# Graph convolution layer, then masked multi-head attention layer, float32

A Trainium2 kernel in Tile, and a series of changes to it. Each change is traced through the code, then its result is given.

The kernel works through 32 groups of two batch entries. Layer 0 normalises, multiplies by the adjacency and the weight, and leaves `X1` and `HT` in DRAM; layer 1 then forms queries, keys and values, scores, exponentials, attention and the output projection. Weight products use a seven-product scheme whose generators `project` and `project2` yield after each of their steps. `after` enters delayed work and `tick` issues what is due, sorted by due tick and then by order of entry, so the Python order fixes the order of issue, and semaphores are derived from the recorded reads and writes. The eight PSUM banks are handed out by `bank` and returned by `give`, while SBUF tiles of one tag share the slots that `bufs` gives, the pool's unless the tile call names its own.

## The inputs

The reference program's inputs, by name, type and shape:

~~~text
x: float32 [64, 256, 512]
adj: float32 [256, 256]
L0_gnn_weight: float32 [512, 512]
L0_gnn_bias: float32 [512]
L1_gnn_Wq: float32 [512, 512]
L1_gnn_bq: float32 [512]
L1_gnn_Wk: float32 [512, 512]
L1_gnn_bk: float32 [512]
L1_gnn_Wv: float32 [512, 512]
L1_gnn_bv: float32 [512]
L1_gnn_Wo: float32 [512, 512]
L1_gnn_bo: float32 [512]
~~~

## The kernel

This version passes the check below.

~~~python
from contextlib import ExitStack
import concourse.bass as bass
import concourse.tile as tile
from concourse import mybir
from concourse.masks import make_identity
from concourse._compat import with_exitstack
F32 = mybir.dt.float32
I32 = mybir.dt.int32
AF = mybir.ActivationFunctionType
ALU = mybir.AluOpType
AX = mybir.AxisListType
P = 128
EPS = 1e-5
SCALE = 1.0 / 8.0
MASKED = -1000000000.0
BOUND = 1.0e22
def load_weight(nc, pool, w, name):
    t = pool.tile([P, w.shape[0] // P, w.shape[1]], F32, name=name)
    nc.sync.dma_start(t, w.rearrange("(c p) o -> p c o", p=P))
    return t
def load_row(queue, pool, b, name):
    t = pool.tile([P, b.shape[0]], F32, name=name)
    queue.dma_start(t, bass.AP(tensor=b.tensor, offset=b.offset, ap=[[0, P], [1, b.shape[0]]]))
    return t
def load_column(nc, pool, b, name):
    t = pool.tile([P, b.shape[0] // P], F32, name=name)
    nc.sync.dma_start(t, b.rearrange("(c p) -> p c", p=P))
    return t
def moments(nc, pool, mv, t, src, name):
    st = pool.tile([P, nc.vector.BN_STATS_DIM], F32, tag="st", name=f"st_{name}_{t}")
    nc.vector.bn_stats(st, src)
    nc.vector.bn_aggr(mv[:, t, :], st)
def norm_scales(nc, pool, mhalf, mv, name):
    n = mv.shape[1]
    rs = pool.tile([P, n], F32, tag="rs", name=f"rs_{name}")
    nb = pool.tile([P, n], F32, tag="nb", name=f"nb_{name}")
    nc.vector.tensor_scalar(rs, mv[:, :, 1], EPS, None, op0=ALU.add)
    nc.vector.tensor_scalar(nb, mv[:, :, 0], -1.0, None, op0=ALU.mult)
    nc.gpsimd.tensor_tensor(rs, rs, mhalf[:, :n], op=ALU.pow)
    nc.gpsimd.tensor_tensor(nb, nb, rs, op=ALU.mult)
    return rs, nb
def general_path(tc, x, adj, w0, b0, wq, bq, wk, bk, wv, bv, wo, bo, out):
    nc = tc.nc
    B, N, D = x.shape
    H, HD = 8, D // 8
    DC, NT, HP = D // P, N // P, H // 2
    with ExitStack() as ctx:
        const = ctx.enter_context(tc.tile_pool(name="g_const", bufs=1))
        act = ctx.enter_context(tc.tile_pool(name="g_act", bufs=1))
        att = ctx.enter_context(tc.tile_pool(name="g_att", bufs=2))
        small = ctx.enter_context(tc.tile_pool(name="g_small", bufs=2))
        psum = ctx.enter_context(tc.tile_pool(name="g_psum", bufs=1, space=bass.MemoryType.PSUM))
        adj_sb = const.tile([P, NT, N], F32, name="g_adj")
        nc.sync.dma_start(adj_sb, adj.rearrange("(t p) m -> p t m", p=P))
        w0_sb = load_weight(nc, const, w0, "g_w0")
        wq_sb = load_weight(nc, const, wq, "g_wq")
        wk_sb = load_weight(nc, const, wk, "g_wk")
        wv_sb = load_weight(nc, const, wv, "g_wv")
        wo_sb = load_weight(nc, const, wo, "g_wo")
        b0_r = load_row(nc.sync, const, b0, "g_b0")
        bv_r = load_row(nc.sync, const, bv, "g_bv")
        bo_r = load_row(nc.sync, const, bo, "g_bo")
        bq_c = load_column(nc, const, bq, "g_bq")
        bk_c = load_column(nc, const, bk, "g_bk")
        ident = const.tile([P, P], F32, name="g_ident")
        make_identity(nc, ident)
        mhalf = const.tile([P, NT], F32, name="g_mhalf")
        nc.vector.memset(mhalf, -0.5)
        adjT = const.tile([P, NT, N], F32, name="g_adjT")
        pa = psum.tile([P, NT, N], F32, tag="mm", name="g_pa", bufs=2)
        for k in range(NT):
            for t in range(NT):
                nc.tensor.transpose(pa[:, k, t * P:(t + 1) * P], adj_sb[:, t, k * P:(k + 1) * P], ident)
        nc.vector.tensor_copy(adjT, pa)
        mask = const.tile([P, NT, N], F32, name="g_mask")
        nc.vector.tensor_scalar(mask, adj_sb, -1.0, 1.0, op0=ALU.mult, op1=ALU.add)
        nc.vector.tensor_scalar(mask, mask, MASKED, None, op0=ALU.mult)
        mask_b = mask.rearrange("p t m -> p (t m)")[:, None, :].to_broadcast([P, 2, NT * N])
        def body(i):
            xt = act.tile([P, NT, D], F32, name="g_xt")
            nc.sync.dma_start(xt, x[bass.ds(i, 1)].rearrange("b (t p) d -> p (b t) d", p=P))
            mv = small.tile([P, NT, 2], F32, name="g_mv0")
            for t in range(NT):
                moments(nc, small, mv, t, xt[:, t, :], "g0")
            rs, nb = norm_scales(nc, small, mhalf, mv, "g0")
            h = act.tile([P, NT, D], F32, name="g_h")
            for t in range(NT):
                nc.scalar.activation(h[:, t, :], xt[:, t, :], AF.Relu, bias=nb[:, t:t + 1], scale=rs[:, t:t + 1])
            nc.gpsimd.tensor_tensor(xt, xt, b0_r[:, None, :].to_broadcast([P, NT, D]), op=ALU.add)
            yT = act.tile([P, DC, N], F32, name="g_yT")
            for d in range(DC):
                ps = psum.tile([P, N], F32, tag="mm", name=f"g_py{d}", bufs=2)
                for k in range(NT):
                    nc.tensor.matmul(ps, h[:, k, d * P:(d + 1) * P], adjT[:, k, :],
                                     start=(k == 0), stop=(k == NT - 1))
                nc.scalar.copy(yT[:, d, :], ps)
            x1 = act.tile([P, NT, D], F32, name="g_x1")
            mv = small.tile([P, NT, 2], F32, name="g_mv1")
            for t in range(NT):
                ps = psum.tile([P, D], F32, tag="mm", name=f"g_pw{t}", bufs=2)
                for d in range(DC):
                    nc.tensor.matmul(ps, yT[:, d, t * P:(t + 1) * P], w0_sb[:, d, :],
                                     start=(d == 0), stop=(d == DC - 1))
                nc.vector.tensor_tensor(x1[:, t, :], ps, xt[:, t, :], op=ALU.add)
                moments(nc, small, mv, t, x1[:, t, :], "g1")
            rs, nb = norm_scales(nc, small, mhalf, mv, "g1")
            h1T = act.tile([P, DC, N], F32, name="g_h1T")
            for t in range(NT):
                h1 = act.tile([P, D], F32, name="g_h1")
                nc.scalar.activation(h1, x1[:, t, :], AF.Relu, bias=nb[:, t:t + 1], scale=rs[:, t:t + 1])
                ps = psum.tile([P, DC, P], F32, tag="mm", name=f"g_ph{t}", bufs=2)
                for d in range(DC):
                    nc.tensor.transpose(ps[:, d, :], h1[:, d * P:(d + 1) * P], ident)
                nc.vector.tensor_copy(h1T[:, :, t * P:(t + 1) * P], ps)
            nc.gpsimd.tensor_tensor(x1, x1, bo_r[:, None, :].to_broadcast([P, NT, D]), op=ALU.add)
            qk = []
            for w, bias, n in ((wq_sb, bq_c, "q"), (wk_sb, bk_c, "k")):
                o = act.tile([P, HP, N], F32, name=f"g_{n}T")
                for m in range(HP):
                    ps = psum.tile([P, N], F32, tag="mm", name=f"g_p{n}{m}", bufs=2)
                    for d in range(DC):
                        nc.tensor.matmul(ps, w[:, d, m * P:(m + 1) * P], h1T[:, d, :],
                                         start=(d == 0), stop=(d == DC - 1))
                    nc.scalar.activation(o[:, m, :], ps, AF.Identity, bias=bias[:, m:m + 1])
                qk.append(o)
            v = act.tile([P, NT, D], F32, name="g_v")
            for t in range(NT):
                ps = psum.tile([P, D], F32, tag="mm", name=f"g_pv{t}", bufs=2)
                for d in range(DC):
                    nc.tensor.matmul(ps, h1T[:, d, t * P:(t + 1) * P], wv_sb[:, d, :],
                                     start=(d == 0), stop=(d == DC - 1))
                nc.vector.tensor_tensor(v[:, t, :], ps, bv_r, op=ALU.add)
            oT = act.tile([P, HP, N], F32, name="g_oT")
            for hp in range(HP):
                ps = psum.tile([P, 2, NT * N], F32, tag="sc", name=f"g_sc{hp}")
                for t in range(NT):
                    for j in range(2):
                        nc.tensor.matmul(ps[:, j, t * N:(t + 1) * N],
                                         qk[0][j * HD:(j + 1) * HD, hp, t * P:(t + 1) * P],
                                         qk[1][j * HD:(j + 1) * HD, hp, :], start=True, stop=True)
                a = att.tile([P, 2 * NT, N], F32, tag="a", name=f"g_a{hp}")
                nc.vector.scalar_tensor_tensor(a.rearrange("p (j t) m -> p j (t m)", j=2), ps, SCALE, mask_b,
                                               op0=ALU.mult, op1=ALU.add)
                nmax = small.tile([P, 2 * NT], F32, name="g_nmax")
                nc.vector.tensor_reduce(nmax, a, AX.X, ALU.max, negate=True)
                den = small.tile([P, 2 * NT], F32, name="g_den")
                for i4 in range(2 * NT):
                    nc.scalar.activation(a[:, i4, :], a[:, i4, :], AF.Exp, bias=nmax[:, i4:i4 + 1],
                                         accum_out=den[:, i4:i4 + 1])
                rden = small.tile([P, 2 * NT], F32, name="g_rden")
                nc.vector.reciprocal(rden, den)
                for i4 in range(2 * NT):
                    nc.gpsimd.tensor_scalar(a[:, i4, :], a[:, i4, :], rden[:, i4:i4 + 1], None, op0=ALU.mult)
                po = psum.tile([P, N], F32, tag="po", name=f"g_po{hp}")
                aT = att.tile([P, 2, NT, N], F32, tag="aT", name=f"g_aT{hp}")
                for j in range(2):
                    ps = psum.tile([P, NT, N], F32, tag="mm", name=f"g_tr{hp}{j}", bufs=2)
                    for k in range(NT):
                        for t in range(NT):
                            nc.tensor.transpose(ps[:, k, t * P:(t + 1) * P],
                                                a[:, j * NT + t, k * P:(k + 1) * P], ident)
                    nc.scalar.copy(aT[:, j], ps)
                    for k in range(NT):
                        nc.tensor.matmul(po[j * HD:(j + 1) * HD, :], v[:, k, (2 * hp + j) * HD:(2 * hp + j + 1) * HD],
                                         aT[:, j, k, :], start=(k == 0), stop=(k == NT - 1))
                nc.vector.tensor_copy(oT[:, hp, :], po)
            for t in range(NT):
                ps = psum.tile([P, D], F32, tag="mm", name=f"g_pp{t}", bufs=2)
                for c in range(HP):
                    nc.tensor.matmul(ps, oT[:, c, t * P:(t + 1) * P], wo_sb[:, c, :],
                                     start=(c == 0), stop=(c == HP - 1))
                nc.vector.tensor_tensor(x1[:, t, :], ps, x1[:, t, :], op=ALU.add)
            nc.sync.dma_start(out[bass.ds(i, 1)].rearrange("b (t p) d -> p (b t) d", p=P), x1)
        with tc.For_i(0, B, 1) as i:
            body(i)
@with_exitstack
def kernel_body(
    ctx: ExitStack,
    tc: tile.TileContext,
    x: bass.AP,
    adj: bass.AP,
    w0: bass.AP,
    b0: bass.AP,
    wq: bass.AP,
    bq: bass.AP,
    wk: bass.AP,
    bk: bass.AP,
    wv: bass.AP,
    bv: bass.AP,
    wo: bass.AP,
    bo: bass.AP,
    out: bass.AP,
):
    nc = tc.nc
    B, N, D = x.shape
    H, HD = 8, D // 8
    DC = D // P
    NT = N // P
    GB = 2
    T = GB * NT
    GN = GB * N
    NG = B // GB
    HQ = 2
    HF = D // 2
    assert (N, D, HD, GN) == (256, 512, 64, 512)
    keep = ctx.enter_context(tc.tile_pool(name="keep", bufs=1))
    stats = keep.tile([P, 2, NG * HQ], F32, name="stats")
    flag = keep.tile([1, 1], I32, name="flag")
    main = ExitStack()
    const = main.enter_context(tc.tile_pool(name="const", bufs=1))
    dram = main.enter_context(tc.tile_pool(name="between", bufs=1, space=bass.MemoryType.DRAM))
    xpool = main.enter_context(tc.tile_pool(name="x", bufs=4))
    act = main.enter_context(tc.tile_pool(name="act", bufs=1))
    tmp = main.enter_context(tc.tile_pool(name="tmp", bufs=3))
    small = main.enter_context(tc.tile_pool(name="small", bufs=4))
    psum = main.enter_context(tc.tile_pool(name="psum", bufs=1, space=bass.MemoryType.PSUM))
    main.enter_context(tc.manual_schedule())
    free_banks, bank_of = list(range(8)), {}
    def bank(shape, name):
        i = free_banks.pop(0)
        t = psum.tile(shape, F32, tag=f"bank{i}", name=name)
        bank_of[id(t)] = (i, t)
        return t
    def give(t):
        free_banks.append(bank_of.pop(id(t))[0])
    clock, later, entered = [0], [], [0]
    def after(delay, fn, *args):
        entered[0] += 1
        later.append((clock[0] + delay, entered[0], fn, args))
    def tick():
        clock[0] += 1
        due = sorted((e for e in later if e[0] <= clock[0]), key=lambda e: e[:2])
        later[:] = [e for e in later if e[0] > clock[0]]
        for _, _, fn, args in due:
            fn(*args)
    X, H0, Q, K, V, OT = {}, {}, {}, {}, {}, {}
    NI = P // 32
    def by_block(dram_k, i):
        return dram_k.rearrange("(i t b) d -> i b t d", i=NI, t=NT)[i]
    def blocks_of(xt, i, k):
        return xt[32 * i:32 * i + 32, k * NT:(k + 1) * NT, :]
    def load(g):
        X[g] = xpool.tile([P, T, D], F32, tag="x", name=f"x_{g}")
        for k in range(GB):
            for i in range(NI):
                nc.sync.dma_start(blocks_of(X[g], i, k), by_block(x[g * GB + k], i))
    def quarter(xt, i, k):
        return xt[:, k * NT:(k + 1) * NT, i * HF:(i + 1) * HF]
    X1 = [dram.tile([GB, N, D], F32, name=f"residual_{g}") for g in range(NG)]
    HT = [dram.tile([P, DC, NI, GB, N // NI], F32, name=f"hidden_{g}") for g in range(NG)]
    load(0)
    adj_r = tmp.tile([P, NT, N], F32, tag="u", name="adj_r")
    for i in range(NI):
        nc.scalar.dma_start(adj_r[32 * i:32 * i + 32], by_block(adj, i))
    b0_r = load_row(nc.scalar, const, b0, "b0_r")
    w0_sb = load_weight(nc, const, w0, "w0_sb")
    ident = const.tile([P, P], F32, name="ident")
    make_identity(nc, ident)
    mhalf = const.tile([P, T], F32, name="mhalf")
    nc.vector.memset(mhalf, -0.5)
    ones = const.tile([P, HD], F32, name="ones")
    nc.vector.memset(ones, 1.0)
    adjT = const.tile([P, NT, N], F32, name="adjT")
    def turn_adjacency():
        adj_p = tmp.tile([P, NT, N], F32, tag="u", name="adj_p")
        for u in range(NT):
            nc.vector.tensor_copy(adj_p[:, u, :].rearrange("p (t i b) -> p i t b", i=NI, t=NT),
                                  adj_r[:, u, :].rearrange("p (i t b) -> p i t b", i=NI, t=NT))
        pa = bank([P, NT, N], "pa")
        for t in range(NT):
            for u in range(NT):
                nc.tensor.transpose(pa[:, t, u * P:(u + 1) * P],
                                    adj_p[:, u, t * P:(t + 1) * P], ident)
        nc.vector.tensor_copy(adjT, pa)
        give(pa)
    maskT = const.tile([P, NT, N], F32, name="maskT")
    maskT_f = maskT.rearrange("p k n -> p (k n)")
    top = const.tile([P, N], F32, name="top")
    top_b = top[:, None, :].to_broadcast([P, 2 * NT, N])
    def masks():
        adj_sb = tmp.tile([P, NT, N], F32, tag="u", name="adj_sb")
        nc.sync.dma_start(adj_sb, adj.rearrange("(t p) m -> p t m", p=P))
        yield
        pm = bank([P, NT, N], "pm")
        for k in range(NT):
            for t in range(NT):
                nc.tensor.transpose(pm[:, k, t * P:(t + 1) * P], adj_sb[:, t, k * P:(k + 1) * P], ident)
        nc.vector.tensor_scalar(maskT, pm, -1.0, 1.0, op0=ALU.mult, op1=ALU.add)
        give(pm)
        yield
        nc.vector.tensor_scalar(maskT, maskT, MASKED, None, op0=ALU.mult)
        yield
        nc.vector.tensor_scalar(adj_sb, adj_sb, -1.0, 1.0, op0=ALU.mult, op1=ALU.add)
        yield
        nc.vector.tensor_scalar(adj_sb, adj_sb, MASKED, None, op0=ALU.mult)
        yield
        rowmax = small.tile([P, NT], F32, tag="rowmax", name="rowmax", bufs=1)
        nc.vector.tensor_reduce(rowmax, adj_sb, AX.X, ALU.max)
        spread = tmp.tile([P, NT, P], F32, tag="u", name="spread")
        nc.vector.tensor_copy(spread, rowmax[:, :, None].to_broadcast([P, NT, P]))
        yield
        pt = bank([P, N], "pt")
        for t in range(NT):
            nc.tensor.transpose(pt[:, t * P:(t + 1) * P], spread[:, t, :], ident)
        nc.vector.tensor_copy(top, pt)
        give(pt)
    L1 = {}
    def load_layer1(n):
        w, bias = {"q": (wq, bq), "k": (wk, bk), "v": (wv, bv), "o": (wo, bo)}[n]
        if n in "qk":
            L1[n] = load_weight(nc, const, w, f"w{n}_sb"), load_column(nc, const, bias, f"b{n}_c")
        elif n == "v":
            L1[n] = load_weight(nc, const, w, "wv_sb"), None
        else:
            bv_c = const.tile([P, DC], F32, name="bv_c")
            wo_sb = const.tile([P, DC, D], F32, name="wo_sb")
            wo_v = w.rearrange("(q h f r) o -> h r q f o", q=HQ, h=4, f=2)
            bv_v = bv.rearrange("(q h f r) -> h r q f", q=HQ, h=4, f=2)
            for h in range(4):
                for q in range(HQ):
                    nc.sync.dma_start(wo_sb[32 * h:32 * h + 32, 2 * q:2 * q + 2, :], wo_v[h, :, q])
                    nc.sync.dma_start(bv_c[32 * h:32 * h + 32, 2 * q:2 * q + 2], bv_v[h, :, q])
            L1[n] = wo_sb, load_row(nc.sync, const, bias, "bo_r"), bv_c
    def out_bias():
        wo_sb, bo_r, bv_c = L1["o"]
        bvb = tmp.tile([P, DC, P], F32, tag="u", name="bvb")
        nc.vector.tensor_copy(bvb, bv_c[:, :, None].to_broadcast([P, DC, P]))
        yield
        ps = bank([P, D], "pbo")
        for d in range(DC):
            nc.tensor.matmul(ps, bvb[:, d, :], wo_sb[:, d, :], start=(d == 0), stop=(d == DC - 1))
        nc.vector.tensor_tensor(bo_r, ps, bo_r, op=ALU.add)
        give(ps)
    W = {}
    def weight_sums(eng, w, n, spread=None):
        def part(i, j):
            return w[:, 2 * j:2 * j + 2, i * HF:(i + 1) * HF]
        s = {m: const.tile([P, 2, HF], F32, name=f"w{n}_{m}") for m in ("s1", "s2", "s4")}
        ops = ((s["s1"], part(1, 0), part(1, 1), ALU.add), (s["s2"], s["s1"], part(0, 0), ALU.subtract),
               (part(1, 0), part(0, 0), part(1, 0), ALU.subtract), (s["s4"], part(0, 1), s["s2"], ALU.subtract))
        for i, (o, p, q, op) in enumerate(ops):
            todo = lambda o=o, p=p, q=q, op=op: eng.tensor_tensor(o, p, q, op=op)
            if spread is None:
                todo()
            else:
                after(spread[i], todo)
        W[n] = dict(s, a11=part(0, 0), a12=part(0, 1), a22=part(1, 1), s3=part(1, 0))
    class Halves:
        def __init__(self, name, tokens, which):
            self.tokens = tokens
            self.t = {n: act.tile([P, 2, N], F32, tag=f"{n}{which}", name=f"{n}_{name}")
                      for n in ("t1", "t2", "t3", "t4")}
        def operand(self, n, c=slice(0, 2)):
            if n[0] == "t":
                return self.t[n][:, c, :]
            j, k = int(n[1]) - 1, int(n[2]) - 1
            return self.tokens[k][:, 2 * j:2 * j + 2, :][:, c, :]
        def sums(self, eng, which=("t1", "t2", "t3", "t4"), c=slice(0, 2)):
            args = {"t1": ("b12", "b11"), "t2": ("b22", "t1"), "t3": ("b22", "b12"), "t4": ("b21", "t2")}
            for n in which:
                p, q = args[n]
                eng.tensor_tensor(self.t[n][:, c, :], self.operand(p, c), self.operand(q, c), op=ALU.subtract)
    def product(ps, s, a, halves, b, by_token, start=True, stop=True):
        for m in range(2):
            for c in range(2):
                w, y = s[a][:, c, :], halves.operand(b, c)
                lhs, rhs = (y[:, m * P:(m + 1) * P], w) if by_token else (w[:, m * P:(m + 1) * P], y)
                nc.tensor.matmul(ps[:, m, :], lhs, rhs, start=(start and m + c == 0), stop=(c == 1),
                                 skip_group_check=True)
    def project(s, halves, by_token, name, place, first, done=None):
        def put(ps, i, k):
            first(place(i, k), ps, i)
        def more(ps, i, k):
            o = place(i, k)
            add(o, ps, o)
        def complete(i, k):
            if done:
                done(i, k)
        pa = bank([P, 2, N], f"{name}a")
        product(pa, s, "a11", halves, "b11", by_token, stop=False)
        put(pa, 0, 0)
        yield
        pc = bank([P, 2, N], f"{name}c")
        product(pc, s, "s3", halves, "t3", by_token, stop=False)
        put(pc, 1, 1)
        yield
        product(pa, s, "s2", halves, "t2", by_token, start=False, stop=False)
        put(pa, 1, 0)
        yield
        pb = bank([P, 2, N], f"{name}b")
        product(pb, s, "a12", halves, "b21", by_token)
        more(pb, 0, 0)
        give(pb)
        complete(0, 0)
        yield
        product(pa, s, "s1", halves, "t1", by_token, start=False, stop=False)
        more(pa, 1, 1)
        complete(1, 1)
        yield
        product(pc, s, "a22", halves, "t4", by_token, start=False)
        more(pc, 1, 0)
        give(pc)
        complete(1, 0)
        yield
        product(pa, s, "s4", halves, "b22", by_token, start=False)
        put(pa, 0, 1)
        give(pa)
        complete(0, 1)
        yield
    ONCE = {"a12": "b21", "a22": "t4", "s4": "b22"}
    FIRST2 = 2
    W2, spare = {}, []
    def block_sums(n):
        todo = []
        for a in ONCE:
            w = W[n][a]
            def part(i, j):
                return w[:, j, i * P:(i + 1) * P]
            s1, s2, s4 = (spare.pop(0) for _ in range(3))
            W2[n, a] = dict(a11=part(0, 0), a12=part(0, 1), a22=part(1, 1), s1=s1, s2=s2, s3=part(1, 0), s4=s4)
            for o, p, q, op in ((s1, part(1, 0), part(1, 1), ALU.add), (s2, s1, part(0, 0), ALU.subtract),
                                (part(1, 0), part(0, 0), part(1, 0), ALU.subtract), (s4, part(0, 1), s2, ALU.subtract)):
                todo.append((nc.gpsimd.tensor_tensor, o, p, q, op))
        return todo
    class Blocks:
        def __init__(self, x, t):
            self.x, self.t = x, t
        def operand(self, n):
            if n[0] == "t":
                return self.t[..., {"t1": 0, "t3": 1, "t2": 2, "t4": 3}[n], :]
            return self.x[..., int(n[1]) - 1, int(n[2]) - 1, :]
        def sums(self, eng):
            t, op = self.t, ALU.subtract
            eng.tensor_tensor(t[..., 0:2, :], self.x[..., :, 1, :], self.x[..., 0, :, :], op=op)
            eng.tensor_tensor(t[..., 2, :], self.operand("b22"), t[..., 0, :], op=op)
            eng.tensor_tensor(t[..., 3, :], self.operand("b21"), t[..., 2, :], op=op)
    def project2(n, halves, blocks, by_token, name, place, first, done=None, add_up=False):
        s = W[n]
        def part(t, i, k):
            m, h = (k, i) if by_token else (i, k)
            t = t if m is None else t[:, m:m + 1, :]
            return t.rearrange("p m (h j) -> p (m h) j", j=P) if h is None else t[:, :, h * P:(h + 1) * P]
        class Inner:
            def __init__(self, a, i, k, own, shared, fresh):
                self.w, self.x, self.own = W2[n, a], blocks[ONCE[a]], own
                self.sum, self.r, self.fresh = shared[:, 0:1, :], shared[:, 1:2, :], fresh
                self.o = place(i, k)
            def mm(self, o, a, b, start=False):
                lhs, rhs = self.w[a], self.x.operand(b)
                if by_token:
                    lhs, rhs = rhs, lhs
                nc.tensor.matmul(o[:, 0, :], lhs, rhs, start=start, stop=True, skip_group_check=True)
            def add(self, src, i, k):
                o = part(self.o, i, k)
                add(o, src.to_broadcast([P, o.shape[1], P]), o)
            def u1(self, start):
                self.mm(self.sum, "a11", "b11", start)
            def only(self, i, k):
                self.mm(part(self.own, i, k), *{(0, 0): ("a12", "b21"), (0, 1): ("s4", "b22"), (1, 0): ("a22", "t4")}[i, k],
                        start=self.fresh)
                self.fresh = False
            def u2(self):
                self.mm(self.sum, "s2", "t2")
            def s3t3(self, start=False):
                self.mm(self.r, "s3", "t3", start)
            def u3(self):
                self.mm(self.sum, "s1", "t1")
        def put(ps, i, k):
            first(place(i, k), ps, i)
        def more(ps, i, k):
            o = place(i, k)
            add(o, ps, o)
        def complete(i, k):
            if done:
                done(i, k)
        pa = bank([P, 2, N], f"{name}a")
        product(pa, s, "a11", halves, "b11", by_token, stop=False)
        put(pa, 0, 0)
        yield
        pc = bank([P, 2, N], f"{name}c")
        product(pc, s, "s3", halves, "t3", by_token, stop=False)
        put(pc, 1, 1)
        yield
        product(pa, s, "s2", halves, "t2", by_token, start=False, stop=False)
        put(pa, 1, 0)
        yield
        pb, px = bank([P, 2, N], f"{name}b"), bank([P, 4, P], f"{name}x")
        p2 = Inner("a12", 0, 0, pb, px[:, 0:2, :], True)
        p4 = Inner("a22", 1, 0, pc, px[:, 2:4, :], False)
        p2.u1(True)
        p2.add(p2.sum, 0, 0)
        for i, k in ((0, 0), (0, 1), (1, 0)):
            p2.only(i, k)
        p4.u1(False)
        p4.add(p4.sum, 0, 0)
        p4.only(0, 0)
        yield
        product(pa, s, "s1", halves, "t1", by_token, start=False, stop=False)
        more(pa, 1, 1)
        complete(1, 1)
        yield
        py = bank([P, 2, P], f"{name}y")
        p3 = Inner("s4", 0, 1, pa, py, False)
        def begin(src, i, k):
            o = part(p3.o, i, k)
            first(o, src, 0, None if by_token else i)
        p3.u1(True)
        if add_up:
            p3.add(p3.sum, 0, 0)
        else:
            begin(p3.sum, 0, 0)
            begin(part(pa, 1, 1), 1, 1)
        p4.only(0, 1)
        p4.only(1, 0)
        for p in (p2, p4):
            p.u2()
            p.add(p.sum, 1, 0)
            p.s3t3()
            p.add(p.r, 1, None)
        yield
        p3.only(1, 0)
        p3.only(0, 0)
        p3.only(0, 1)
        if not add_up:
            begin(part(pa, 1, 0), 1, 0)
            begin(part(pa, 0, 1), 0, 1)
        p3.u2()
        p3.add(p3.sum, 1, 0)
        if add_up:
            more(pa, 0, 1)
        else:
            p3.add(part(pa, 0, 0), 0, 0)
        give(pa)
        for m, n in ((0, N), (1, P)) if add_up else ((slice(0, 3), P),):
            o, u = (t if add_up else t.rearrange("p m (h j) -> p (m h) j", j=P) for t in (place(0, 0), pb))
            add(o[:, m, 0:n], u[:, m, 0:n], o[:, m, 0:n])
        give(pb)
        more(pc, 1, 0)
        give(pc)
        for p in (p2, p4):
            p.u3()
            p.add(p.sum, None, 1)
        give(px)
        complete(0, 0)
        complete(1, 0)
        p3.s3t3()
        p3.add(p3.r, 1, None)
        p3.u3()
        p3.add(p3.sum, None, 1)
        give(py)
        complete(0, 1)
        yield
    def add(o, ps, u):
        nc.vector.tensor_tensor(o, ps, u, op=ALU.add)
    def add_to(o, ps, i):
        add(o, ps, o)
    def ready(g, moments_at, scales_at, relus_at, biases_at, batches=1):
        xt = X[g]
        mv = small.tile([P, T, 2], F32, tag="mv", name=f"mv0_{g}")
        n = T // batches
        h = []
        def scales(i):
            h.append(norm_scales(nc, small, mhalf, mv[:, i * n:(i + 1) * n, :], f"0_{g}_{i}"))
            if i == 0:
                H0[g] = act.tile([P, T, D], F32, tag="h", name=f"h_{g}", bufs=2)
        def relu(t):
            rs, nb = h[t // n]
            nc.scalar.activation(H0[g][:, t, :], xt[:, t, :], AF.Relu,
                                 bias=nb[:, t % n:t % n + 1], scale=rs[:, t % n:t % n + 1])
        def bias(t):
            nc.gpsimd.tensor_tensor(xt[:, t, :], xt[:, t, :], b0_r, op=ALU.add)
        for t in range(T):
            after(moments_at[t], moments, nc, small, mv, t, xt[:, t, :], f"0_{g}")
            if (t + 1) % n == 0:
                after(scales_at[t // n], scales, t // n)
            after(relus_at[t], relu, t)
            after(biases_at[t], bias, t)
    def layer0(g):
        xt, h = X.pop(g), H0.pop(g)
        yT = act.tile([P, DC, GN], F32, tag=f"yT{g % 2}", name=f"yT_{g}")
        halves = Halves(f"y_{g}", [yT[:, :, k * N:(k + 1) * N] for k in range(GB)], g % 2 if g < NG - 1 else 0)
        pss = {}
        def adjacency(d, b):
            if d not in pss:
                pss[d] = bank([P, GN], f"py_{g}_{d}")
            for k in range(NT):
                nc.tensor.matmul(pss[d][:, b * N:(b + 1) * N], h[:, b * NT + k, d * P:(d + 1) * P],
                                 adjT[:, k, :], start=(k == 0), stop=(k == NT - 1))
        if g == 0:
            for d in range(DC):
                adjacency(d, 0)
        for d in range(DC):
            for b in range(1 if g == 0 else 0, GB):
                adjacency(d, b)
            ps = pss.pop(d)
            nc.scalar.copy(yT[:, d, :], ps)
            give(ps)
            halves.sums(nc.gpsimd, ("t1",) if d < 2 else ("t3", "t2"), d % 2)
            if d == 3:
                halves.sums(nc.gpsimd, ("t4",))
            yield
        mv = small.tile([P, T, 2], F32, tag="mv", name=f"mv1_{g}")
        st = [small.tile([P, 2, nc.vector.BN_STATS_DIM], F32, tag="st1", name=f"st1_{g}_{t}", bufs=8) for t in range(T)]
        h1 = act.tile([P, T, D], F32, tag="h1", name=f"h1_{g}")
        r = act.tile([P, DC * NI, GB, NT, 32], F32, tag="r", name=f"r_{g}")
        done = []
        def relu(k, rs, nb):
            for t in range(NT):
                nc.scalar.activation(h1[:, k * NT + t, :], xt[:, k * NT + t, :], AF.Relu,
                                     bias=nb[:, t:t + 1], scale=rs[:, t:t + 1])
        def turn(k):
            for t in range(NT):
                nc.vector.transpose(r[:, :, k, t, :], h1[:, k * NT + t, :].rearrange("p (j b) -> p j b", b=32))
        def leave_residual(k):
            for i in range(NI):
                nc.sync.dma_start(by_block(X1[g][k], i), blocks_of(xt, i, k))
        def leave_hidden():
            dst = HT[g].rearrange("(j f) d i k n -> i f d j (k n)", f=32)
            for i in range(NI):
                nc.sync.dma_start(dst[i], r[32 * i:32 * i + 32].rearrange("p (d j) k t b -> p d j (k t b)", j=NI))
        def finished(i, k):
            o = quarter(xt, i, k)
            for t in range(NT):
                nc.vector.bn_stats(st[k * NT + t][:, i, :], o[:, t, :])
            done.append(k)
            if done.count(k) == 2:
                s = slice(k * NT, (k + 1) * NT)
                for t in range(k * NT, (k + 1) * NT):
                    nc.vector.bn_aggr(mv[:, t, :], st[t])
                rs, nb = norm_scales(nc, small, mhalf, mv[:, s, :], f"1_{g}_{k}")
                wait = 2 if g < NG - 1 else 3
                after(wait, relu, k, rs, nb)
                after(1 if len(done) < 4 else 2, leave_residual, k)
                after(wait + 1, turn, k)
                if len(done) == 4:
                    after(wait + 2, leave_hidden)
        yield from project(W["0"], halves, True, f"w_{g}", lambda i, k: quarter(xt, i, k), add_to, finished)
    H1T, HH, HO = {}, {}, {}
    def load_hidden(g):
        H1T[g] = xpool.tile([P, GB, DC, N], F32, tag="x", name=f"h1T_{g}")
        for k in range(GB):
            nc.sync.dma_start(H1T[g][:, k].rearrange("p d n -> p (d n)").rearrange("p (i n) -> p i n", n=N // NI),
                              HT[g][:, :, :, k, :].rearrange("p d i n -> p (d i) n"))
    def load_residual(g):
        X[g] = xpool.tile([P, T, D], F32, tag="x", name=f"x1_{g}")
        nc.sync.dma_start(X[g], X1[g].rearrange("k (t p) d -> p (k t) d", p=P))
    def hidden_sums(g, *steps):
        HH[g] = Halves(f"h_{g}", [H1T[g][:, k] for k in range(GB)], 0 if g else 1)
        for step, n in zip(steps, ("t3", "t1", "t2", "t4")):
            after(step, HH[g].sums, nc.gpsimd, (n,))
    H2, O2 = {}, {}
    def block_hidden(g, step):
        t = act.tile([P, GB, 4, P], F32, tag="t2", name=f"t2_{g}")
        t4 = act.tile([P, 4, P], F32, tag="t24", name=f"t24_{g}")
        x = H1T[g][:, :, 2:4, :].rearrange("p k c (n j) -> p k c n j", j=P)
        H2[g] = block_sums_of(x, t, HH[g], t4, nc.gpsimd, step)
    def block_outputs(g, eng, step):
        x = OT[g][:, 2:4, :].rearrange("p c (k n j) -> p k c n j", k=GB, j=P)
        if g < NG - 1:
            t4 = act.tile([P, 4, P], F32, tag="t24o", name=f"t24o_{g}")
            t = AS["rest"][:, 2:4, :].rearrange("p k (q j) -> p k q j", j=P)
        else:
            t4 = act.tile([P, 4, P], F32, tag="t24", name=f"t24o_{g}")
            t = act.tile([P, GB, 4, P], F32, tag="t2", name=f"t2o_{g}")
        O2[g] = block_sums_of(x, t, HO[g], t4, eng, step)
    def block_sums_of(x, t, halves, t4, eng, step):
        both = Blocks(x, t)
        last = Blocks(halves.t["t4"].rearrange("p c (n j) -> p c n j", j=P), t4)
        after(step, both.sums, eng)
        after(step + 1, last.sums, eng)
        return {"b21": Blocks(x[:, 0], t[:, 0]), "b22": Blocks(x[:, 1], t[:, 1]), "t4": last}
    def queries_keys(g):
        for n, store in (("q", Q), ("k", K)):
            store[g] = {}
            bias = L1[n][1]
            def first(o, ps, i, m=None):
                for c in range(2) if m is None else (m,):
                    to, src = (o[:, c, :], ps[:, c, :]) if m is None else (o, ps)
                    nc.scalar.activation(to, src, AF.Identity, bias=bias[:, 2 * i + c:2 * i + c + 1])
            def place(i, k):
                if (i, k) not in store[g]:
                    store[g][i, k] = act.tile([P, 2, N], F32, tag=f"{n}{i}{k}", name=f"{n}_{g}_{i}{k}")
                return store[g][i, k]
            if g < FIRST2:
                yield from project(W[n], HH[g], False, f"{n}_{g}", place, first)
            else:
                yield from project2(n, HH[g], H2[g], False, f"{n}_{g}", place, first)
    def values(g):
        v = act.tile([P, HQ, GB, NT, HF], F32, tag="yT0", name=f"v_{g}")
        V[g] = {(i, k): v[:, i, k] for i in range(HQ) for k in range(GB)}
        def first(o, ps, i, m=None):
            nc.scalar.copy(o, ps)
        def place(i, k):
            return V[g][i, k]
        if g < FIRST2:
            yield from project(W["v"], HH.pop(g), True, f"v_{g}", place, first)
        else:
            yield from project2("v", HH.pop(g), H2.pop(g), True, f"v_{g}", place, first)
    def quarter_of(batch, i):
        return batch.rearrange("(t p) d -> p t d", p=P)[:, :, i * HF:(i + 1) * HF]
    def post(g):
        xt = X.pop(g)
        halves = HO.pop(g)
        def place(i, k):
            return quarter(xt, i, k)
        complete = []
        def done(i, k):
            complete.append(k)
            if g == NG - 1:
                nc.sync.dma_start(quarter_of(out[g * GB + k], i), quarter(xt, i, k))
            elif complete.count(k) == 2:
                nc.sync.dma_start(out[g * GB + k].rearrange("(t p) d -> p t d", p=P), xt[:, k * NT:(k + 1) * NT, :])
        if g < FIRST2:
            yield from project(W["o"], halves, True, f"o_{g}", place, add_to, done)
        else:
            yield from project2("o", halves, O2.pop(g), True, f"o_{g}", place, add_to, done, add_up=True)
    A, AS = {}, {}
    def score(g, qd, sum_delay):
        pair = [act.tile([P, GB, 2 * NT, N], F32, tag="h", name=f"a_{g}_{qd}_{c}", bufs=2) for c in range(2)]
        for c in range(2):
            for b in range(GB):
                ps = [bank([P, NT * N], f"sc_{g}_{qd}_{c}{b}_{j}") for j in range(2)]
                q, k = Q[g][qd, b], K[g][qd, b]
                for kt in range(NT):
                    for j in range(2):
                        nc.tensor.matmul(ps[j][:, kt * N:(kt + 1) * N],
                                         k[j * HD:(j + 1) * HD, c, kt * P:(kt + 1) * P],
                                         q[j * HD:(j + 1) * HD, c, :], start=True, stop=True)
                a = A[c, b] = pair[c][:, b]
                for j in range(2):
                    nc.vector.scalar_tensor_tensor(a[:, j * NT:(j + 1) * NT, :].rearrange("p k n -> p (k n)"),
                                                   ps[j], SCALE, maskT_f, op0=ALU.mult, op1=ALU.add)
                    give(ps[j])
                if (g, qd) == (NG - 1, 1) and c + b == 2:
                    after(2, lambda a: nc.vector.tensor_tensor(a, a, top_b, op=ALU.subtract), a)
                else:
                    nc.gpsimd.tensor_tensor(a, a, top_b, op=ALU.subtract)
                after((3, 4, 5, 8 if sum_delay > 3 else 6)[2 * c + b], exponent, a)
                after(sum_delay + 2 * c + b, key_sum, g, qd, c, b)
    def exponent(a):
        nc.scalar.activation(a, a, AF.Exp)
    def key_sum(g, qd, c, b):
        if c + b == 0:
            AS["all"] = act.tile([P, 2, GB, 2, N], F32, tag="h1", name=f"as_{g}_{qd}")
        AS[c, b] = AS["all"][:, c, b]
        a4 = A[c, b].rearrange("p (j k) n -> p j k n", j=2)
        nc.gpsimd.tensor_tensor(AS[c, b], a4[:, :, 0, :], a4[:, :, 1, :], op=ALU.add)
    def attend(g, qd):
        pd = bank([P, GN], f"pden_{g}_{qd}")
        po = [bank([P, GN], f"pav_{g}_{qd}_{f}") for f in range(2)]
        for b in range(GB):
            for h in range(4):
                nc.tensor.matmul(pd[h * 32:(h + 1) * 32, b * N:(b + 1) * N], ones[:, 0:32], AS[h // 2, b][:, h % 2, :],
                                 start=True, stop=True, tile_position=(0, h * 32))
        for b in range(GB):
            v = V[g][qd, b]
            for k in range(NT):
                for f in range(2):
                    for h in range(4):
                        nc.tensor.matmul(po[f][h * 32:(h + 1) * 32, b * N:(b + 1) * N],
                                         v[:, k, h * HD + f * 32:h * HD + f * 32 + 32],
                                         A[h // 2, b][:, (h % 2) * NT + k, :],
                                         start=(k == 0), stop=(k == NT - 1), tile_position=(0, h * 32))
        i = g * HQ + qd
        if i == 0:
            AS["rest"] = act.tile([P, 4, GN], F32, tag="yT1", name="rest")
        den, rden = AS["rest"][:, 0, :], AS["rest"][:, 1, :]
        nc.scalar.activation(den, pd, AF.Identity, accum_out=stats[:, 0, i:i + 1])
        give(pd)
        def invert(c):
            nc.vector.reciprocal(rden[:, c * P:(c + 1) * P], den[:, c * P:(c + 1) * P])
        early = 2 if g >= FIRST2 and (g, qd) != (NG - 1, 1) else 4
        for c in range(early):
            invert(c)
        if qd == 0:
            last = g == NG - 1
            OT[g] = (xpool if last else act).tile([P, DC, GN], F32, tag="x" if last else "r", name=f"oT_{g}")
            HO[g] = Halves(f"o_{g}", [OT[g][:, :, k * N:(k + 1) * N] for k in range(GB)], 0 if last else 1)
        def note():
            nc.scalar.activation(den, rden, AF.Identity, accum_out=stats[:, 1, i:i + 1])
        def divide():
            for c in range(early, 4):
                invert(c)
            for f in range(2):
                nc.vector.tensor_tensor(OT[g][:, 2 * qd + f, :], po[f], rden, op=ALU.mult)
                give(po[f])
            if g < NG - 1:
                after(3, note)
            else:
                note()
            eng = nc.gpsimd if g < NG - 1 else nc.vector
            wait = 5 if g == NG - 2 else 0
            sums = lambda: HO[g].sums(eng, ("t3", "t2", "t4"))
            if qd == 0:
                HO[g].sums(eng, ("t1",))
            else:
                if wait:
                    after(wait, sums)
                else:
                    sums()
                if g >= FIRST2:
                    block_outputs(g, eng, wait + 2)
        after(1, divide)
    def run(gen, steps=99):
        for _ in zip(range(steps), gen):
            tick()
    side = [[] for _ in range(NG)]
    mask_steps, bias_steps = masks(), out_bias()
    STEPS = 11
    for i, n in enumerate("qkvo"):
        side[2 + 2 * i].append((load_layer1, n))
        side[4 + 4 * i].append((lambda n: weight_sums(nc.gpsimd, L1[n][0], n, [2 + STEPS * j for j in range(4)]), n))
    for i in range(2):
        side[13 + i].append((lambda: next(bias_steps, None),))
    for i in range(7):
        side[20 + i].append((lambda: next(mask_steps, None),))
    ready(0, (0, 0, 2, 2), (0, 2), (1, 1, 3, 3), (5, 5, 6, 6), batches=2)
    load(1)
    tick()
    turn_adjacency()
    tick()
    weight_sums(nc.vector, w0_sb, "0", (0, 0, 6, 7))
    load(2)
    tick()
    tick()
    for g in range(NG):
        for fn, *args in side[g]:
            fn(*args)
        if g == 0:
            ready(1, (1, 2, 3, 4), (5,), (6, 7, 8, 9), (7, 8, 9, 10))
            ready(2, (8, 8, 10, 11), (12,), (16, 17, 18, 19), (17, 18, 19, 20))
        elif g + 2 < NG:
            ready(g + 2, (1, 4, 7, 8), (9,), (16, 17, 18, 19), (17, 17, 18, 19))
        if g == NG - 2:
            hidden_sums(0, 1, 2, 16, 16)
        steps = layer0(g)
        run(steps, 4)
        if g + 3 < NG:
            load(g + 3)
        if g == NG - 3:
            load_hidden(0)
        if g == NG - 1:
            load_hidden(1)
            break
        run(steps)
    run(queries_keys(0))
    score(0, 0, 12)
    tick()
    run(steps)
    hidden_sums(1, 1, 2, 6, 7)
    run(values(0))
    for g in range(NG):
        attend(g, 0)
        load_residual(g)
        if g + 2 < NG:
            load_hidden(g + 2)
        score(g, 1, 5 if g < NG - 1 else 3)
        tick()
        for t in range(T):
            after((9 if g < NG - 1 else 4) + t, lambda t, xt: nc.gpsimd.tensor_tensor(xt[:, t, :], xt[:, t, :], L1["o"][1], op=ALU.add), t, X[g])
        if g == 0:
            for n, tag in ((4 * DC, "w0_sb"), (4, "w0_s1"), (4, "w0_s2"), (4, "w0_s4"), (4, "adjT"), (4, "b0_r")):
                t = const.tile([P, n, P], F32, tag=tag, name=f"spare_{tag}")
                spare.extend(t[:, i, :] for i in range(n))
        for n, at in (("q", 7),) if g == 0 else (("k", 1), ("v", 5)) if g == 1 else (("o", 2),) if g == 2 else ():
            for i, work in enumerate(block_sums(n)):
                after(at + i // 3, *work)
        if g + 1 < NG:
            run(queries_keys(g + 1))
        else:
            last = post(g - 1)
            run(last, 5)
        attend(g, 1)
        if g + 1 < NG:
            score(g + 1, 0, 5)
            tick()
            run(values(g + 1))
            if g + 2 < NG:
                hidden_sums(g + 2, 2, 3, 4, 5)
                if g + 2 >= FIRST2:
                    block_hidden(g + 2, 6)
                run(post(g))
    tick()
    run(last)
    last = post(NG - 1)
    run(last, 4)
    bad = tmp.tile([P, 2 * NG * HQ], F32, tag="u", name="bad")
    worst = small.tile([P, 1], F32, tag="worst", name="worst", bufs=1)
    nc.vector.tensor_scalar(bad, stats.rearrange("p s i -> p (s i)"), BOUND, None, op0=ALU.is_gt)
    nc.vector.tensor_reduce(worst, bad, AX.X, ALU.max)
    pf = bank([1, 1], "pf")
    nc.tensor.matmul(pf, worst, ones[:, 0:1], start=True, stop=True)
    nc.vector.tensor_copy(flag, pf)
    give(pf)
    run(last)
    main.close()
    again = nc.values_load(flag[0:1, 0:1], min_val=0, max_val=P)
    with tc.If(again > 0):
        general_path(tc, x, adj, w0, b0, wq, bq, wk, bk, wv, bv, wo, bo, out)
_INS = ['x', 'adj', 'L0_gnn_weight', 'L0_gnn_bias', 'L1_gnn_Wq', 'L1_gnn_bq', 'L1_gnn_Wk', 'L1_gnn_bk',
        'L1_gnn_Wv', 'L1_gnn_bv', 'L1_gnn_Wo', 'L1_gnn_bo']
_OUTS = [((64, 256, 512), 'float32')]
def kernel(**inputs):
    import numpy as _np
    import concourse.bacc as _bacc
    import concourse.tile as _tile
    from concourse import mybir as _mybir
    from concourse.bass_utils import run_bass_kernel_spmd as _run
    nc = _bacc.Bacc("TRN2", target_bir_lowering=False, num_devices=1)
    arrays, args = {}, []
    for name in _INS:
        a = _np.ascontiguousarray(inputs[name])
        arrays[f"in_{name}_dram"] = a
        args.append(nc.dram_tensor(f"in_{name}_dram", a.shape, _mybir.dt.from_np(a.dtype), kind="ExternalInput").ap())
    for i, (shape, dtype) in enumerate(_OUTS):
        dt = _mybir.dt.from_np(_np.dtype(dtype))
        args.append(nc.dram_tensor(f"out_{i}_dram", shape, dt, kind="ExternalOutput").ap())
    with _tile.TileContext(nc) as tc:
        kernel_body(tc, *args)
    r = _run(nc, [arrays], core_ids=[0])
    got = tuple(r.results[0][f"out_{i}_dram"] for i in range(len(_OUTS)))
    return got[0]
~~~

## The check

Each version is built for the chip and then run in the instruction-level simulator with its race detector on. The run must end, and the outputs must be finite and agree with the reference within bounds. A version can fail by a data race (a PSUM bank conflict among them), a semaphore race, a deadlock, NaN or inf, wrong values, a read of memory that it has not written, or a refusal by the build. The simulator fills memory that was never written with NaN and refuses most reads of bytes that still belong to an earlier tile. Tile gives a tile its slot at its first write; tiles of one tag take their slots in the order in which the code first writes them, while other ready work may be reordered; a deadlock over slots is found when the kernel is built.

## Change 1, to the kernel above

~~~diff
--- before.py
+++ after.py
@@ -735,7 +735,7 @@
                     after(2, lambda a: nc.vector.tensor_tensor(a, a, top_b, op=ALU.subtract), a)
                 else:
                     nc.gpsimd.tensor_tensor(a, a, top_b, op=ALU.subtract)
-                after((3, 4, 5, 8 if sum_delay > 3 else 6)[2 * c + b], exponent, a)
+                after((3, 4, 5, 8)[2 * c + b], exponent, a)
                 after(sum_delay + 2 * c + b, key_sum, g, qd, c, b)
     def exponent(a):
         nc.scalar.activation(a, a, AF.Exp)
@@ -854,7 +854,7 @@
         load_residual(g)
         if g + 2 < NG:
             load_hidden(g + 2)
-        score(g, 1, 5 if g < NG - 1 else 3)
+        score(g, 1, 5)
         tick()
         for t in range(T):
             after((9 if g < NG - 1 else 4) + t, lambda t, xt: nc.gpsimd.tensor_tensor(xt[:, t, :], xt[:, t, :], L1["o"][1], op=ALU.add), t, X[g])
~~~

The change gives the last group's second `score` the same `sum_delay` of 5 as the other groups, and fixes the fourth `exponent` delay at 8. Two things are to be checked: whether every `exponent` and `key_sum` of that `score` is issued before `attend(NG - 1, 1)` reads `A` and `AS`, and whether each `key_sum` is issued after the `exponent` of the same `A[c, b]`.

Count ticks from the call `score(g, 1, 5)` of the last group. The plain `tick()` is 1 and `run(last, 5)` adds five, so `attend(g, 1)` is called at 6. The `exponent` entries are due at 3, 4, 5 and 8, the `key_sum` entries at 5, 6, 7 and 8. At 6, `AS[1, 0]` and `AS[1, 1]` are still slices of the tile from `score(NG - 1, 0)`.

Tag `"h1"` has one slot. The new tile's first write, issued at 5, waits for the old tile's last readers: the `pd` matmuls with `h` = 2 and 3. Before them stands `h` = 0, which reads the new `AS[0, 0]`. Matmuls start and complete in program order (the Trainium skill, "TensorE: Matmul & The Clock Gate"). The write waits for `h` = 2, that for `h` = 0, and that for the write.

Each `key_sum` does follow its `exponent`: 3/5, 4/6, 5/7, and at 8/8 `exponent` was entered first. The `exponent` at 8 misses the read of `A[1, 1]` at 6, a fault in values only; the slot deadlock stops the build first.

Verdict: it deadlocks.

Result: the version deadlocked.

~~~text
DeadlockException: Deadlock detected!
Tile as_31_1_21366 (needed by I-21367, InstTensorTensor from kernel.py::747) is waiting for a slot of tag 'h1' of pool 'act' (bufs=1); all of that tag's slots are held by as_31_0_21187.
If the tiles on a line above must be live at the same time, raise bufs= for their tag or give some of them another tag.
  line 918, in kernel: with _tile.TileContext(nc) as tc:
~~~

## Change 2, to the kernel above

~~~diff
--- before.py
+++ after.py
@@ -655,14 +655,9 @@
         x = H1T[g][:, :, 2:4, :].rearrange("p k c (n j) -> p k c n j", j=P)
         H2[g] = block_sums_of(x, t, HH[g], t4, nc.gpsimd, step)
     def block_outputs(g, eng, step):
+        t4 = act.tile([P, 4, P], F32, tag="t24o", name=f"t24o_{g}")
         x = OT[g][:, 2:4, :].rearrange("p c (k n j) -> p k c n j", k=GB, j=P)
-        if g < NG - 1:
-            t4 = act.tile([P, 4, P], F32, tag="t24o", name=f"t24o_{g}")
-            t = AS["rest"][:, 2:4, :].rearrange("p k (q j) -> p k q j", j=P)
-        else:
-            t4 = act.tile([P, 4, P], F32, tag="t24", name=f"t24o_{g}")
-            t = act.tile([P, GB, 4, P], F32, tag="t2", name=f"t2o_{g}")
-        O2[g] = block_sums_of(x, t, HO[g], t4, eng, step)
+        O2[g] = block_sums_of(x, AS["rest"][:, 2:4, :].rearrange("p k (q j) -> p k q j", j=P), HO[g], t4, eng, step)
     def block_sums_of(x, t, halves, t4, eng, step):
         both = Blocks(x, t)
         last = Blocks(halves.t["t4"].rearrange("p c (n j) -> p c n j", j=P), t4)
@@ -735,7 +730,7 @@
                     after(2, lambda a: nc.vector.tensor_tensor(a, a, top_b, op=ALU.subtract), a)
                 else:
                     nc.gpsimd.tensor_tensor(a, a, top_b, op=ALU.subtract)
-                after((3, 4, 5, 8 if sum_delay > 3 else 6)[2 * c + b], exponent, a)
+                after((3, 4, 5, 8)[2 * c + b], exponent, a)
                 after(sum_delay + 2 * c + b, key_sum, g, qd, c, b)
     def exponent(a):
         nc.scalar.activation(a, a, AF.Exp)
@@ -773,9 +768,8 @@
         for c in range(early):
             invert(c)
         if qd == 0:
-            last = g == NG - 1
-            OT[g] = (xpool if last else act).tile([P, DC, GN], F32, tag="x" if last else "r", name=f"oT_{g}")
-            HO[g] = Halves(f"o_{g}", [OT[g][:, :, k * N:(k + 1) * N] for k in range(GB)], 0 if last else 1)
+            OT[g] = act.tile([P, DC, GN], F32, tag="r", name=f"oT_{g}")
+            HO[g] = Halves(f"o_{g}", [OT[g][:, :, k * N:(k + 1) * N] for k in range(GB)], 1)
         def note():
             nc.scalar.activation(den, rden, AF.Identity, accum_out=stats[:, 1, i:i + 1])
         def divide():
@@ -800,7 +794,7 @@
                     sums()
                 if g >= FIRST2:
                     block_outputs(g, eng, wait + 2)
-        after(1, divide)
+        after(1 if g < NG - 1 or qd else 8, divide)
     def run(gen, steps=99):
         for _ in zip(range(steps), gen):
             tick()
~~~

The change puts the last group's `OT`, `HO` and block sums in the other groups' buffers, issues its first `divide` after eight ticks, and fixes the fourth `exponent` delay at 8. Two things are to be checked: whether `free_banks` can supply every `bank` call in `attend(NG - 1, 1)`, and whether `post(NG - 2)` has issued its last read of the previous `"r"` tile before `OT[NG - 1]` is first written.

Count ticks from `attend(NG - 1, 0)`, when all eight banks are free. It pops `pd` and two `po` banks and gives `pd` back, leaving six. `score` pops and gives two at a time. `run(last, 5)` issues five steps of `post(NG - 2)`, which pop `pa`, `pc`, `pb` and `px` and give none, leaving two. `attend(g, 1)` is called at 6, while the `divide` that gives the first `po` pair is due at 8. `pd` takes one bank, the first `po` takes the other, and the second `po` calls `free_banks.pop(0)` on an empty list.

`OT[NG - 1]` would be first written in tick 7, by the `divide` of `attend(NG - 1, 1)`. The seventh step of `post(NG - 2)` follows tick 8, and its `p3.only(0, 1)` reads `"b22"` from the earlier `"r"` tile. So the last read is not issued before the first write: a second fault. A third is the `exponent` of `A[1, 1]` at 8, after its `key_sum` at 6. Both lie after 6, and the build stops at 6.

Verdict: the build refuses it.

Result: the version was refused by the build.

~~~text
IndexError: pop from empty list
  line 913, in kernel: kernel_body(tc, *args)
  line 867, in kernel_body: attend(g, 1)
  line 745, in attend: po = [bank([P, GN], f"pav_{g}_{qd}_{f}") for f in range(2)]
  line 220, in bank: i = free_banks.pop(0)
~~~

## Change 3, to the kernel above

~~~diff
--- before.py
+++ after.py
@@ -655,14 +655,9 @@
         x = H1T[g][:, :, 2:4, :].rearrange("p k c (n j) -> p k c n j", j=P)
         H2[g] = block_sums_of(x, t, HH[g], t4, nc.gpsimd, step)
     def block_outputs(g, eng, step):
+        t4 = act.tile([P, 4, P], F32, tag="t24o", name=f"t24o_{g}")
         x = OT[g][:, 2:4, :].rearrange("p c (k n j) -> p k c n j", k=GB, j=P)
-        if g < NG - 1:
-            t4 = act.tile([P, 4, P], F32, tag="t24o", name=f"t24o_{g}")
-            t = AS["rest"][:, 2:4, :].rearrange("p k (q j) -> p k q j", j=P)
-        else:
-            t4 = act.tile([P, 4, P], F32, tag="t24", name=f"t24o_{g}")
-            t = act.tile([P, GB, 4, P], F32, tag="t2", name=f"t2o_{g}")
-        O2[g] = block_sums_of(x, t, HO[g], t4, eng, step)
+        O2[g] = block_sums_of(x, AS["rest"][:, 2:4, :].rearrange("p k (q j) -> p k q j", j=P), HO[g], t4, eng, step)
     def block_sums_of(x, t, halves, t4, eng, step):
         both = Blocks(x, t)
         last = Blocks(halves.t["t4"].rearrange("p c (n j) -> p c n j", j=P), t4)
~~~

The change makes `block_outputs` use `AS["rest"]` and the tag `t24o` for the last group too, in place of tiles of tags `t2` and `t24`. Two things are to be checked: whether `post(NG - 2)` has issued its last read of rows 2 and 3 of `AS["rest"]` before the last group's sums overwrite them, and whether its last read of `t24o` precedes the next `t24o` tile's first write.

Count ticks from `attend(NG - 1, 0)`. `attend(g, 1)` is called at 6 and its `divide` runs at 7, where `wait` is 0 and `block_outputs(g, eng, wait + 2)` enters `both.sums` for 9 and `last.sums` for 10. `run(last)` issues the sixth step of `post(NG - 2)` before tick 8 and the seventh before tick 9. In that seventh step row 2 of `AS["rest"]` is last read by `p2` in `p.u3()`, and row 3 by `p3.u3()`. The write at 9 is recorded after these reads and therefore waits for them. `post(NG - 1)` first reads the new rows in its fourth step, after tick 12, by `p2.only(1, 0)`. `den` and `rden` are rows 0 and 1, so they are untouched.

Tag `t24o` has one slot. The tile of group `NG - 2` is written at 1 and last read by `p4` in `p.u3()`, also in the seventh step. Calling `act.tile` at 7 takes no slot. The next tile's first write is `last.sums` at 10, so every reader that must release the slot has already been issued.

Verdict: it passes the check.

Result: the version passed the check.

## Change 4, to the kernel above

~~~diff
--- before.py
+++ after.py
@@ -800,7 +800,7 @@
                     sums()
                 if g >= FIRST2:
                     block_outputs(g, eng, wait + 2)
-        after(1, divide)
+        after(1 if g < NG - 1 or qd else 8, divide)
     def run(gen, steps=99):
         for _ in zip(range(steps), gen):
             tick()
~~~

The change issues the last group's first `divide` eight ticks after its `attend` instead of one. Two things are to be checked: whether `rden` still holds the first quarter's reciprocals when that `divide` multiplies by them, and whether `free_banks` has an entry for every `bank` call made in `attend(NG - 1, 1)`.

Count ticks from `attend(NG - 1, 0)`. The plain `tick()` is 1, `run(last, 5)` brings 2 to 6, and `attend(g, 1)` is called at 6. The first quarter's `divide` is now due at 8. In between, `attend(g, 1)` writes `den` from its own `pd` and, with `early` equal to 4, inverts all four column blocks into `rden`. The first `divide` would then find none of the first quarter's reciprocals, so `rden` does not keep its values.

All eight banks are free at the start. The first `attend` pops three and gives `pd`, leaving six, and its two `po` banks return only in `divide`. `score` returns what it pops. Five steps of `post(NG - 2)` pop `pa`, `pc`, `pb` and `px` and give none, leaving two. `attend(g, 1)` needs three at once: `pd` takes one, the first `po` takes the last, and the second `po` pops from an empty `free_banks`. The two `bank` lines stand above the lines that write `den` and `rden`, so the build stops before `rden` is rewritten.

Verdict: the build refuses it.

Result: the version was refused by the build.

~~~text
IndexError: pop from empty list
  line 919, in kernel: kernel_body(tc, *args)
  line 873, in kernel_body: attend(g, 1)
  line 750, in attend: po = [bank([P, GN], f"pav_{g}_{qd}_{f}") for f in range(2)]
  line 220, in bank: i = free_banks.pop(0)
~~~
